# A change to a kernel

A Trainium2 kernel in raw Bass. Each change is traced through the code before it is run; then its result is given, and at the end why.

## The inputs

From the reference program:

~~~python
kernel_name = 'mk_dlrm_tower_d1_rec_r8_ca6f78'
~~~

The reference program's inputs, by name, type and shape:

~~~text
r_dense_features: float32 [2048, 128]
ids: int32 [2048, 26]
tbl_0: float32 [1000, 128]
tbl_1: float32 [12500, 128]
tbl_2: float32 [1250, 128]
tbl_3: float32 [125000, 128]
tbl_4: float32 [1250, 128]
tbl_5: float32 [1250, 128]
tbl_6: float32 [1250, 128]
tbl_7: float32 [1000, 128]
tbl_8: float32 [1000, 128]
tbl_9: float32 [12500, 128]
tbl_10: float32 [1000, 128]
tbl_11: float32 [1250, 128]
tbl_12: float32 [1250, 128]
tbl_13: float32 [1250, 128]
tbl_14: float32 [1250, 128]
tbl_15: float32 [1000, 128]
tbl_16: float32 [1250, 128]
tbl_17: float32 [12500, 128]
tbl_18: float32 [12500, 128]
tbl_19: float32 [1250, 128]
tbl_20: float32 [1250, 128]
tbl_21: float32 [1250, 128]
tbl_22: float32 [1000, 128]
tbl_23: float32 [1000, 128]
tbl_24: float32 [1250, 128]
tbl_25: float32 [1250, 128]
W_top1: float32 [607, 512]
b_top1: float32 [512]
W_top2: float32 [512, 256]
b_top2: float32 [256]
W_top3: float32 [256, 1]
~~~

## The kernel

This version passes the check below. Parts that the changes do not touch are left out, as marked.

~~~python
from contextlib import ExitStack
import concourse.bass as bass
from concourse import mybir
F32 = mybir.dt.float32
F32R = mybir.dt.float32r
I32 = mybir.dt.int32
ALU = mybir.AluOpType
ACT = mybir.ActivationFunctionType
P = 128
D = 128
QUAD = 32
J = P // QUAD
BANK = 512
BLOCK = 2
WIDE = BLOCK * P
E_RING = 8
X_SLOTS = 2
HOT_RING = 3
# ... lines 19 to 27 stand in the diff
    out = []
    for i, x in enumerate(positions):
        if out and x == out[-1][1] + out[-1][2]:
            out[-1][2] += 1
        else:
            out.append([i, x, 1])
    return out
def dlrm_kernel(nc, dense, ids, id_columns, tables, w1, b1, w2, b2, w3, out):
    B = dense.shape[0]
    TILES = B // P
    F = len(tables)
    V = F + 1
    C = V - 1
    PAIRS = V * C // 2
    N1, N2 = w2.shape
    M1, M2 = N1 // P, N2 // P
    CH = 3
    PC = PAIRS // CH
    assert PC * CH == PAIRS and PC <= P and sum(GROUPS) == TILES and B == P * TILES
    NH = len(HOT)
    BLOCKS = TILES // BLOCK
    assert len(HOT_TABLES) == BLOCKS and max(HOT_TABLES) == NH
    chunks = [tables[f].shape[0] // KR for f in HOT]
    assert all(tables[f].shape[0] == KR * n for f, n in zip(HOT, chunks))
    chunk_at = [sum(chunks[:i]) for i in range(NH + 1)]
    kinds = sorted(set(chunks))
    row_at = {n: sum(kinds[:k]) for k, n in enumerate(kinds)}
    slot_of = [sorted(HOT).index(f) for f in HOT]
    units = [(n, range(i, min(i + 2, HOT_TABLES[n]))) for n in range(BLOCKS) for i in range(0, HOT_TABLES[n], 2)]
    UNITS = len(units)
    units_to = [sum(m < n for m, _ in units) for n in range(BLOCKS + 1)]
    hot_groups, steps = [], []
    for u, (n, pair) in enumerate(units):
        for half, i in enumerate(pair):
            for c in range(0, chunks[i], HOT_WIDE):
                w = min(HOT_WIDE, chunks[i] - c)
                steps += [(len(hot_groups), k) for k in range(w)]
                hot_groups.append((u, half, i, c, w))
    STEPS, HOTS = len(steps), len(hot_groups)
    hots_to = [sum(x[0] < u for x in hot_groups) for u in range(UNITS + 1)]
    steps_to = [sum(chunks[i] for _, pair in units[:u] for i in pair) for u in range(UNITS + 1)]
    low_pieces = [(i, x, min(x + BANK, chunks[i] * D)) for i in range(NH) for x in range(0, chunks[i] * D, BANK)]
    lows_to = [sum(i < n for i, _, _ in low_pieces) for n in range(NH + 1)]
    first_use = {}
    for a, (u, half, i, c, w) in enumerate(hot_groups):
        first_use.setdefault(i, a)
    members = []
    for t in range(TILES):
# ... lines 76 to 81 stand in the diff
        ring_rows[k % E_RING] += len(m) - (0 in m)
        gathers_by.append(ring_rows[k % E_RING])
    XW = P * V
    first_pair = [g * C - g * (g - 1) // 2 for g in range(V)]
# ... lines 86 to 154 stand in the diff
            return ctx.enter_context(nc.sbuf_tensor(name, shape, dt))
        def sem(name):
            return ctx.enter_context(nc.semaphore(name))
        ident = sb("ident", [P, P])
        ids_sb = sb("ids_sb", [P, TILES * F], I32)
        row_of_i = sb("row_of_i", [P, sum(kinds)], I32)
        rows_in = sb("rows_in", [P, E_RING, GATHER_GROUP, D])
        vecs = sb("vecs", [P, X_SLOTS, XW])
        tab_hi = sb("tab_hi", [P, chunk_at[NH], D], F32R)
        tab_lo = sb("tab_lo", [P, chunk_at[NH], D], F32R)
        id_rows = sb("id_rows", [P, ID_RING, 2 * WIDE], I32)
        hots = sb("hots", [P, HOT_RING, HOT_WIDE, WIDE], F32R)
        picked = sb("picked", [P, 2, NH, WIDE])
        gram = sb("gram", [P, C * BLOCK * QUAD])
        pairs_row = sb("pairs_row", [P, J, PAIRS])
        pairs_col = sb("pairs_col", [P, CH, BLOCK, J, QUAD])
        dense_col = sb("dense_col", [P, 3, BLOCK, P])
        w1_dense = sb("w1_dense", [P, N1])
        w1_pairs = sb("w1_pairs", [P, CH, N1])
        w2_sb = sb("w2_sb", [P, M1, N2])
        w3_sb = sb("w3_sb", [P, M2])
        b1_sb = sb("b1_sb", [P, M1])
        b2_sb = sb("b2_sb", [P, M2])
        hidden = sb("hidden", [P, M1 + M2, WIDE])
        y_sb = sb("y_sb", [P, TILES])
        h1, h2 = hidden[:, 0:M1, :], hidden[:, M1:M1 + M2, :]
        flat = {"hidden": hidden[:, :, :].rearrange("p m n -> p (m n)"), "gram": gram[:, :],
                "w2": w2_sb[:, :, :].rearrange("p m n -> p (m n)"), "vecs1": vecs[:, 1, :],
                "pairs_row": pairs_row[:, :, :].rearrange("p j n -> p (j n)"),
                "w1_pairs": w1_pairs[:, :, :].rearrange("p c n -> p (c n)")}
        rooms = [("hidden", 0), ("gram", 0), ("w2", 0), ("vecs1", 0), ("vecs1", 1), ("vecs1", 2), ("pairs_row", 0),
                 ("w1_pairs", 0), ("hidden", 0), ("pairs_row", 0)][:NH]
        room_of = [name for name, _ in rooms]
        last_in = {name: max(i for i in range(NH) if room_of[i] == name) for name in room_of}
        stage = [flat[name][0:KR, n * chunks[i] * D:(n + 1) * chunks[i] * D] for i, (name, n) in enumerate(rooms)]
        w1_second = flat["hidden"][:, M1 * WIDE:M1 * WIDE + N1]
        assert M2 * WIDE == N1
        turn_ps = ctx.enter_context(nc.psum_tensor("turn_ps", [P, BANK], F32))
        gram_ps = [ctx.enter_context(nc.psum_tensor(f"gram_ps{i}", [P, BANK], F32)) for i in range(2)]
        mlp_ps = [ctx.enter_context(nc.psum_tensor(f"mlp_ps{i}", [P, BANK], F32)) for i in range(2)]
        pick_ps = [ctx.enter_context(nc.psum_tensor(f"pick_ps{i}", [P, BANK], F32)) for i in range(2)]
        row_of = ctx.enter_context(nc.psum_tensor("row_of", [P, sum(kinds)], F32))
        ids_landed = sem("ids_landed")
        landed = [sem(f"landed{s}") for s in range(E_RING)]
        dense_landed = [sem(f"dense_landed{s}") for s in range(2)]
        table_landed = [sem(f"table_landed{i}") for i in range(NH)]
        id_rows_landed = [sem(f"id_rows_landed{s}") for s in range(ID_RING)]
        weights_landed = sem("weights_landed")
# ... lines 203 to 205 left out
        gram_zero = sem("gram_zero")
# ... lines 207 to 209 left out
        table_lo = sem("table_lo")
        turned = sem("turned")
        turn_taken = sem("turn_taken")
        picks_placed = sem("picks_placed")
        hot_made = sem("hot_made")
        hot_used = sem("hot_used")
        pick_taken = sem("pick_taken")
        gram_done = sem("gram_done")
# ... lines 218 to 220 left out
        y_stored = sem("y_stored")
        WEIGHT_LOADS = 2 + CH + 4
        block = ctx.enter_context(nc.Block())
        def wait_taken(eng, number):
            eng.wait_ge(bank_taken[number % 2], number // 2 + 1)
        def slot_vecs(t):
            return vecs[:, t % X_SLOTS, :].rearrange("p (s v) -> p s v", v=V)
        def gram_of(g):
            return gram[:, 0:C * GROUPS[g] * QUAD].rearrange("p (f k q) -> p f k q", f=C, q=QUAD)
        def unit_ids(u):
            n, pair = units[u]
            lo, hi = sorted((HOT[pair[0]], HOT[pair[-1]]))
            return id_columns[lo:hi + 1:max(1, hi - lo), n * WIDE:(n + 1) * WIDE]
# ... lines 234 to 242 stand in the diff
            eng.dma_start(stage[i][KR_A:KR, :], rows[KR_A:KR, :]).then_inc(table_landed[i], 16)
        @block.sync
        def _(sp):
            sp.dma_start(ids_sb[:, :], ids.rearrange("(p t) f -> p (t f)", t=TILES)).then_inc(ids_landed, 16)
            def load_dense(t):
                k = group_at[t]
                if k >= E_RING:
                    sp.wait_ge(turned, k - E_RING + 1)
                sp.dma_start(rows_in[:, k % E_RING, 0, :],
                             dense.rearrange("(p t) d -> t p d", t=TILES)[t]).then_inc(dense_landed[t % 2], 16)
            def load_ids(u):
                if u >= ID_RING:
                    sp.wait_ge(hot_made, hots_to[u - ID_RING + 1])
                m = len(units[u][1])
# ... lines 257 to 262 stand in the diff
            load_ids(1)
            load_table(sp, 3)
            load_ids(2)
            load_table(sp, 5)
            load_table(sp, 6)
            load_dense(1)
            load_table(sp, 7)
            load_ids(3)
            for i in range(HOT_TABLES[1], NH):
                if room_of[i] in room_of[:i]:
                    sp.wait_ge(table_lo, lows_to[1 + max(k for k in range(i) if room_of[k] == room_of[i])])
                load_table(sp, i)
            load_ids(4)
            sp.dma_start(w1_dense[:, :], w1[0:D, :]).then_inc(weights_landed, 16)
            sp.dma_start(w3_sb[:, :], w3.rearrange("(k p) n -> p (k n)", p=P),
                         allow_slow_non_contiguous=True).then_inc(weights_landed, 16)
            sp.dma_start(b1_sb[:, :], b1.rearrange("(k p) -> p k", p=P),
                         allow_slow_non_contiguous=True).then_inc(weights_landed, 16)
            sp.dma_start(b2_sb[:, :], b2.rearrange("(k p) -> p k", p=P),
                         allow_slow_non_contiguous=True).then_inc(weights_landed, 16)
            sp.wait_ge(table_lo, lows_to[last_in["w2"] + 1])
            sp.dma_start(w2_sb[:, :, :], w2.rearrange("(k p) n -> p k n", p=P)).then_inc(weights_landed, 16)
# ... lines 285 to 300 stand in the diff
        @block.gpsimd
        def _(pool):
            nc.gpsimd.memset(ident[:, :], 0.0).then_inc(row_of_made, 1)
            pool.wait_ge(row_of_made, 1)
            nc.gpsimd.affine_select(out=ident[:, :], in_=ident[:, :], compare_op=ALU.not_equal, fill=1.0, base=0,
                                    pattern=[[-1, P]], channel_multiplier=1).then_inc(ident_ready, 1)
            for n in kinds:
                nc.gpsimd.iota(row_of_i[:, row_at[n]:row_at[n] + n], [[1, n]], base=0,
                               channel_multiplier=n).then_inc(row_of_made, 1)
            pool.wait_ge(ids_landed, 16)
            for t in range(TILES):
                for g, group in enumerate(members[t]):
                    k = group_at[t] + g
                    if k >= E_RING:
                        pool.wait_ge(turned, k - E_RING + 1)
                    for i, pos in enumerate(group):
# ... lines 317 to 319 left out
                        nc.gpsimd.indirect_dma_start(
                            rows_in[:, k % E_RING, i, :], None, tables[f],
                            bass.IndirectOffsetOnAxis(ap=ids_sb[:, t * F + f:t * F + f + 1], axis=0),
                        ).then_inc(landed[k % E_RING], 16)
        @block.tensor
        def _(pe):
            def take_bank(number):
                if number >= 2:
                    wait_taken(pe, number - 2)
                return number % 2
            def turn(t, g):
                k = group_at[t] + g
                pe.wait_ge(landed[k % E_RING], 16 * gathers_by[k])
                if g == 0:
                    pe.wait_ge(dense_landed[t % 2], 16 * (t // 2 + 1))
                if k >= 1:
                    pe.wait_ge(turn_taken, k)
                for i in range(len(members[t][g])):
# ... lines 338 to 370 stand in the diff
                                              flat[:, s * V + 1:(s + 1) * V], flat[:, s * V:s * V + C],
                                              start=True, stop=True)
                if q == QUAD // 2 - 1:
                    mm.then_inc(gram_done, 1)
            def rows(g, fill):
                w = GROUPS[g] * QUAD
                per = P // w
                if fill[0] == 0:
                    pe.wait_ge(gram_taken, 2 * (g_last[g] + 1))
                if g == 0 and fill[0] == 0:
                    pe.wait_ge(table_lo, lows_to[NH])
                b = take_bank(use_at["rows", g, fill])
                for i, f in enumerate(fill[::per]):
                    n = min(per, fill[-1] + 1 - f)
                    mm = nc.tensor.transpose(mlp_ps[b][0:n * w, i * P:(i + 1) * P],
                                             gram[:, f * w:(f + n) * w], ident[:, :])
                mm.then_inc(bank_full[b], 1)
            def pairs(g, c):
                w = GROUPS[g] * QUAD
                if c == 0:
                    wait_taken(pe, use_at["rows", g, FILLS[-1]])
                    wait_taken(pe, use_at["rows", g, FILLS[-2]])
                b = take_bank(use_at["pairs", g, c])
                for j in range(J):
                    mm = nc.tensor.transpose(mlp_ps[b][0:PC, j * w:(j + 1) * w],
                                             pairs_row[0:w, j, c * PC:(c + 1) * PC], ident[0:w, 0:w])
                mm.then_inc(bank_full[b], 1)
            def layer1(g, m):
                n = GROUPS[g] * P
                if g == 0 and m == 0:
                    pe.wait_ge(w1_added, 1)
                    pe.wait_ge(weights_landed, 16 * WEIGHT_LOADS)
                if m == 0:
                    pe.wait_ge(turn_taken, group_at[g_last[g]] + 1)
                    wait_taken(pe, use_at["pairs", g, CH - 1])
                    wait_taken(pe, use_at["pairs", g, CH - 2])
                b = take_bank(use_at["layer1", g, m])
                nc.tensor.matmul(mlp_ps[b][:, 0:n], w1_dense[:, m * P:(m + 1) * P],
                                 dense_col[:, g % 3, 0:GROUPS[g], :].rearrange("p k s -> p (k s)"),
                                 start=True, stop=False)
                for c in range(CH):
                    mm = nc.tensor.matmul(
                        mlp_ps[b][:, 0:n], w1_pairs[0:PC, c, m * P:(m + 1) * P],
                        pairs_col[0:PC, c, 0:GROUPS[g], :, :].rearrange("p k j q -> p (k j q)"),
                        start=False, stop=(c == CH - 1))
                mm.then_inc(bank_full[b], 1)
            def layer2(g, m):
                n = GROUPS[g] * P
                b = take_bank(use_at["layer2", g, m])
                for k in range(M1):
                    wait_taken(pe, use_at["layer1", g, k])
                    mm = nc.tensor.matmul(mlp_ps[b][:, 0:n], w2_sb[:, k, m * P:(m + 1) * P], h1[:, k, 0:n],
                                          start=(k == 0), stop=(k == M1 - 1))
                mm.then_inc(bank_full[b], 1)
            def layer3(g, _):
                b = take_bank(use_at["layer3", g, 0])
                for m in range(M2):
                    wait_taken(pe, use_at["layer2", g, m])
                for k in range(GROUPS[g]):
                    for m in range(M2):
# ... lines 431 to 451 stand in the diff
            number = use_at["rows", g, fill]
            b = number % 2
            eng.wait_ge(bank_full[b], number // 2 + 1)
            for k, f in enumerate(fill):
                i, n = divmod(k, per)
                src = mlp_ps[b][n * w:(n + 1) * w, i * P:(i + 1) * P].rearrange("p (j v) -> p j v", j=J)
                op = copy(pairs_row[0:w, :, first_pair[f]:first_pair[f] + C - f], src[:, :, f:C])
            op.then_inc(bank_taken[b], 1)
        @block.vector
        def _(dve):
            def bank_ready(number):
                dve.wait_ge(bank_full[number % 2], number // 2 + 1)
                return number % 2
            def low_half(i, _):
                dve.wait_ge(table_landed[i], 32)
                low = tab_lo[0:KR, chunk_at[i]:chunk_at[i + 1], :].rearrange("p c d -> p (c d)")
                for n in range(lows_to[i], lows_to[i + 1]):
                    _, x, y = low_pieces[n]
                    dve.wait_ge(hi_shown, n + 1)
                    nc.vector.tensor_tensor(low[:, x:y], stage[i][:, x:y], mlp_ps[n % 2][0:KR, 0:y - x],
                                            ALU.subtract).then_inc(table_lo, 1)
            def hot(a):
                u, half, i, c, w = hot_groups[a]
                if a == hots_to[u]:
                    dve.wait_ge(id_rows_landed[u % ID_RING], 16 * (u // ID_RING + 1))
                if a >= HOT_RING:
                    dve.wait_ge(hot_used, a - HOT_RING + 1)
                at = id_half(u, half) * WIDE
                row = row_at[chunks[i]] + c
                nc.vector.tensor_tensor(
                    hots[0:KR, a % HOT_RING, 0:w, :],
                    id_rows[0:KR, u % ID_RING, at:at + WIDE].unsqueeze(1).to_broadcast([KR, w, WIDE]),
                    row_of[0:KR, row:row + w].unsqueeze(2).to_broadcast([KR, w, WIDE]),
                    ALU.is_equal).then_inc(hot_made, 1)
            def take_products(t, h):
                g = group_of[t]
                k = t - g_first[g]
                dve.wait_ge(gram_done, 2 * t + h + 1)
                nc.vector.tensor_copy(
                    gram_of(g)[:, :, k, QUAD // 2 * h:QUAD // 2 * (h + 1)],
                    gram_ps[h][:, 0:QUAD // 2 * C].rearrange("p (q f) -> p f q", f=C),
                ).then_inc(gram_taken, 1)
            def rows(g, fill):
                if rows_on_dve(fill):
                    take_rows(dve, nc.vector.tensor_copy, g, fill)
            def pairs(g, c):
                w = GROUPS[g]
                b = bank_ready(use_at["pairs", g, c])
                nc.vector.tensor_copy(
# ... lines 501 to 514 stand in the diff
                        share[name](x, y)
            dve.wait_ge(row_of_made, 1 + len(kinds))
            nc.vector.tensor_copy(row_of[:, :], row_of_i[:, :]).then_inc(row_of_ready, 1)
            for h in range(2):
                nc.vector.memset(gram_ps[h][:, :], 0.0).then_inc(gram_zero, 1)
            dve.wait_ge(row_of_ready, 1)
            low_half(0, 0)
# ... lines 522 to 535 stand in the diff
                act.wait_ge(table_landed[i], 32)
                high = tab_hi[0:KR, chunk_at[i]:chunk_at[i + 1], :].rearrange("p c d -> p (c d)")
                nc.scalar.copy(high, stage[i]).then_inc(table_hi, 1)
                act.wait_ge(table_hi, i + 1)
                for n in range(lows_to[i], lows_to[i + 1]):
                    _, x, y = low_pieces[n]
                    if n >= 2:
                        act.wait_ge(table_lo, n - 1)
                    nc.scalar.copy(mlp_ps[n % 2][0:KR, 0:y - x], high[:, x:y]).then_inc(hi_shown, 1)
            def take_pick(u):
                n, pair = units[u]
                act.wait_ge(hot_used, hots_to[u + 1])
                if n >= 2:
                    act.wait_ge(picks_placed, BLOCK * (n - 1))
                a, b = slot_of[pair[0]], slot_of[pair[-1]]
                assert b >= a
# ... lines 552 to 569 stand in the diff
                for i, pos, n in runs(members[t][g]):
                    op = nc.scalar.copy(slot[:, :, pos:pos + n],
                                        turn_ps[:, i * P:(i + n) * P].rearrange("p (v s) -> p s v", v=n))
# ... lines 573 to 580 stand in the diff
                    at = slot_of[HOT.index(features[i])]
                    op = nc.scalar.copy(slot_vecs(t)[:, :, pos:pos + m],
                                        picked[:, n % 2, at:at + m, k * P:(k + 1) * P].rearrange("p v s -> p s v"))
                if which[-1] == units_to[n + 1] - units_to[n] - 1:
                    op.then_inc(picks_placed, 1)
            def rows(g, fill):
                if not rows_on_dve(fill):
                    if g == 0:
                        act.wait_ge(table_lo, lows_to[last_in["pairs_row"] + 1])
                    take_rows(act, nc.scalar.copy, g, fill)
            def bank_ready(number):
                act.wait_ge(bank_full[number % 2], number // 2 + 1)
                return number % 2
            def layer1(g, m):
                n = GROUPS[g] * P
                if g == 0 and m == 0:
                    act.wait_ge(table_lo, lows_to[last_in["hidden"] + 1])
                    act.wait_ge(weights_landed, 16 * WEIGHT_LOADS)
                    act.wait_ge(w1_added, 1)
                b = bank_ready(use_at["layer1", g, m])
                nc.scalar.activation(h1[:, m, 0:n], mlp_ps[b][:, 0:n], ACT.Relu,
                                     bias=b1_sb[:, m:m + 1]).then_inc(bank_taken[b], 1)
            def layer2(g, m):
                n = GROUPS[g] * P
                b = bank_ready(use_at["layer2", g, m])
                nc.scalar.activation(h2[:, m, 0:n], mlp_ps[b][:, 0:n], ACT.Relu,
                                     bias=b2_sb[:, m:m + 1]).then_inc(bank_taken[b], 1)
            def layer3(g, _):
                b = bank_ready(use_at["layer3", g, 0])
# ... lines 610 to 616 stand in the diff
                        share[name](x, y)
            for i in ACT_LOADS:
# ... lines 619 to 639 stand in the diff
    from concourse.bass_utils import run_bass_kernel_spmd
    nc = bacc.Bacc("TRN2", target_bir_lowering=False, num_devices=1)
    arrays = {}
    def dram_in(name, a):
        a = np.ascontiguousarray(a)
        arrays[name] = a
        return nc.dram_tensor(name, a.shape, mybir.dt.from_np(a.dtype), kind="ExternalInput").ap()
    ids = np.asarray(inputs["ids"])
    B, F = ids.shape
    tiles = B // P
    dense = dram_in("dense", inputs["r_dense_features"])
    ids_ap = dram_in("ids", ids)
# ... lines 652 to 658 left out
~~~

## The check

Each version is built for the chip and then run in the instruction-level simulator with its race detector on. The run must end, and the outputs must be finite and agree with the reference within bounds. A version can fail by a data race, a semaphore race, a deadlock, NaN or inf, wrong values, a read of memory that it has not written, or a refusal by the build. The simulator fills memory that was never written with NaN and refuses most reads of bytes that still belong to an earlier tile.

## Change 1, to the kernel above

~~~diff
--- before.py
+++ after.py
@@ -19,9 +19,12 @@
 HOT_WIDE = 4
 ID_RING = 3
 GATHER_GROUP = 4
+HOT_STEP = 0.295
+LATE = 0.4
+TABLE_AT = (6.0, 3.1)
 ACT_LOADS = [0, 2, 4]
 HOT = [0, 7, 8, 10, 15, 22, 23, 24, 6]
-HOT_TABLES = [8, 8, 8, 9, 8, 9, 8, 9]
+HOT_TABLES = [8, 9, 9, 9, 9, 9, 9, 9]
 GROUPS = [2, 2, 2, 2, 2, 2, 2, 1, 1]
 KR, KR_A = 125, 112
 def runs(positions):
@@ -76,6 +79,7 @@
         arrive = [0] + [f + 1 for f in range(F) if f not in HOT[:HOT_TABLES[t // BLOCK]]]
         members.append([arrive[g:g + GATHER_GROUP] for g in range(0, len(arrive), GATHER_GROUP)])
     group_at = [sum(len(m) for m in members[:t]) for t in range(TILES)]
+    group_of_turn = [(t, g) for t in range(TILES) for g in range(len(members[t]))]
     ring_rows = [0] * E_RING
     gathers_by = []
     for k, m in enumerate(m for tile in members for m in tile):
@@ -86,69 +90,178 @@
     g_first = [sum(GROUPS[:g]) for g in range(len(GROUPS))]
     g_last = [g_first[g] + GROUPS[g] - 1 for g in range(len(GROUPS))]
     group_of = [g for g, w in enumerate(GROUPS) for _ in range(w)]
-    BURSTS = 4
-    AHEAD = 1
-    def steps_after(t, i):
-        n, k = divmod(t * BURSTS + i + 1 + AHEAD, BLOCK * BURSTS)
-        here, then = steps_to[units_to[min(n + 1, BLOCKS)]], steps_to[units_to[min(n + 2, BLOCKS)]]
-        return here + (then - here) * k // (BLOCK * BURSTS)
-    def mixed(picks, others):
-        out = []
-        for n, piece in enumerate(others):
-            out += [piece] + picks[-(-len(picks) * n // len(others)):-(-len(picks) * (n + 1) // len(others))]
-        return out if others else list(picks)
-    TURN_AFTER = [0, 1, 1, 2, 3, 3]
+    QUARTERS = 4
     ROWS_FILL = 8
     FILLS = [range(r, min(r + ROWS_FILL, C)) for r in range(0, C, ROWS_FILL)]
-    rows_of = lambda g: [("rows", g, r) for r in FILLS]
     rows_on_dve = lambda fill: (FILLS.index(fill) - len(FILLS)) % 2 == 1
-    pairs_of = lambda g: [("pairs", g, c) for c in range(CH)]
-    layer1_of = lambda g: [("layer1", g, m) for m in range(M1)]
-    layer2_of = lambda g: [("layer2", g, m) for m in range(M2)]
-    layer3_of = lambda g: [("layer3", g, 0)]
-    after = {(t, i): [] for t in range(TILES) for i in range(BURSTS)}
-    before = {t: [] for t in range(TILES + 1)}
-    late = {part: [] for part in ("layer1", "layer2", "layer3")}
-    for i in range(HOT_TABLES[1], NH):
-        after[0, 1 + 2 * (i - HOT_TABLES[1])] += [("table", i, 0)]
-    after[2, 0] += [("w1_add", 0, 0)]
-    for g, e in enumerate(g_last[:-1]):
-        after[e + 1, 0] += rows_of(g)[:2]
-        after[e + 1, 1] += rows_of(g)[2:]
-        after[e + 1, 2] += pairs_of(g)[:1]
-        after[e + 1, 3] += pairs_of(g)[1:]
-        layers = layer1_of(g) + layer2_of(g) + layer3_of(g)
-        start, end = BURSTS * (e + 2), BURSTS * (g_last[g + 1] + 1) + 2
-        for n, part in enumerate(layers):
-            t, i = divmod(start + (end - start) * n // len(layers), BURSTS)
-            if t < TILES:
-                after[t, i].append(part)
+    row_pieces = [[("rows", g, r) for r in FILLS] + [("pairs", g, c) for c in range(CH)] for g in range(len(GROUPS))]
+    layer_pieces = [[("layer1", g, m) for m in range(M1)] + [("layer2", g, m) for m in range(M2)] + [("layer3", g, 0)]
+                    for g in range(len(GROUPS))]
+    def planned():
+        order, put = [], {}
+        pe, act, dve, pool = 8.0, 8.0, 3.0, 3.5
+        bank_free, banks = [0.0, 0.0], 0
+        turn_free, gram_free, pick_free = 0.0, [0.0, 0.0], [0.0, 0.0]
+        landed, turned, hot_at, done = [], [], {}, {}
+        turns = [(t, g) for t in range(TILES) for g in range(len(members[t]))]
+        prods = [(t, i) for t in range(TILES) for i in range(QUARTERS)]
+        rows, layers = [x for g in row_pieces for x in g], [x for g in layer_pieces for x in g]
+        picks = list(range(HOTS))
+        to_place = [(t, x) for t in range(TILES)
+                    for x in ([range(0, units_to[t // BLOCK + 1] - units_to[t // BLOCK])] if t % BLOCK else
+                              [range(0, units_to[t // BLOCK + 1] - units_to[t // BLOCK] - 1),
+                               range(units_to[t // BLOCK + 1] - units_to[t // BLOCK] - 1,
+                                     units_to[t // BLOCK + 1] - units_to[t // BLOCK])])]
+        if True:
+            to_place = [(0, range(x, x + 1)) for x in range(units_to[1])] + [x for x in to_place if x[0] > 0]
+        def append(piece, at):
+            order.append(piece)
+            put[piece] = at
+        def shown(i):
+            return TABLE_AT[0] + TABLE_AT[1] * i
+        def low(i, dve, act):
+            for _ in range(lows_to[i + 1] - lows_to[i]):
+                dve = max(dve, act) + 0.65
+            return dve
+        def high(i, act):
+            return max(act, shown(i)) + 1.04 + 0.3 * (lows_to[i + 1] - lows_to[i])
+        lo_at = {}
+        for i in range(2):
+            act = high(i, act)
+            if i == 0:
+                dve = low(0, dve, act)
+                for a in range(HOT_RING):
+                    dve += hot_groups[a][4] * HOT_STEP + 0.05
+                    hot_at[a] = dve
             else:
-                late[part[0]].append(part)
-    g = len(GROUPS) - 1
-    before[TILES] = (mixed(late["layer1"], rows_of(g)) + mixed(late["layer2"], pairs_of(g))
-                     + mixed(late["layer3"], layer1_of(g)) + layer2_of(g) + layer3_of(g))
-    def between(t, i):
-        picks = [("pick", t, s) for s in range(steps_after(t, i - 1), steps_after(t, i))]
-        turns = [("turn", t + 1, g) for g in range(len(members[t + 1])) if TURN_AFTER[g] == i
-                 ] if t + 1 < TILES else []
-        return mixed(picks, mixed(after[t, i], turns))
-    def at_first():
-        out = []
-        n = steps_after(0, -1)
-        table_after = {chunk_at[i] - 3 * HOT_WIDE: i for i in range(2, HOT_TABLES[1])}
-        assert max(table_after) < n
-        for s in range(n):
-            out.append(("pick", 0, s))
-            out += [("table", table_after[s], 0)] if s in table_after else []
-            out += [("turn", 0, g) for g in range(len(members[0]))
-                    if s + 1 == n * (4 * len(members[0]) + 6 * (g + 1)) // (10 * len(members[0]))]
-        return out
+                dve = low(1, dve, act)
+            lo_at[i] = dve
+        w1_waits = True
+        while prods or layers or picks or rows:
+            k = len(landed)
+            while k < len(turns) and (k < E_RING or k - E_RING < len(turned)):
+                t, g = turns[k]
+                pool = max(pool, turned[k - E_RING] if k >= E_RING else 0.0) + 1.247 * len([x for x in members[t][g] if x])
+                landed.append(pool + 2.2)
+                k += 1
+            while to_place:
+                t, x = to_place[0]
+                u = units_to[t // BLOCK] + x[-1]
+                if ("took", u) not in done or t >= X_SLOTS and ("products", t - X_SLOTS, QUARTERS - 1) not in put:
+                    break
+                append(("place", t, x), act)
+                act = max(act, done["took", u], done[("products", t - X_SLOTS)] if t >= X_SLOTS else 0.0) + 0.25 + 0.3 * len(x)
+                done["placed", t] = act
+                to_place.pop(0)
+            ready = []
+            if len(turned) < len(landed):
+                t, g = turns[len(turned)]
+                old = group_of[t] - 3
+                if (t < X_SLOTS or ("products", t - X_SLOTS, QUARTERS - 1) in put) and \
+                        (g or old < 0 or ("layer1", old, M1 - 1) in put):
+                    ready.append((max(landed[len(turned)] + LATE, turn_free), 0, ("turn", t, g)))
+            if prods:
+                t, i = prods[0]
+                last = group_at[t] + len(members[t]) - 1
+                g = group_of[t]
+                if len(turned) > last and not any(x[0] == t for x in to_place) and \
+                        (i != 1 or t != g_first[g] or g == 0 or row_pieces[g - 1][len(FILLS) - 1] in put):
+                    ready.append((max(done["turn", last], done["placed", t], gram_free[i // 2] if i % 2 == 0 else 0.0), 1,
+                                  ("products", t, i)))
+            if rows:
+                piece = rows[0]
+                g, n = piece[1], row_pieces[piece[1]].index(piece)
+                free = bank_free[banks % 2]
+                if ("products", g_last[g], QUARTERS - 1) in put and (
+                        n != len(FILLS) or g == 0 or ("layer1", g - 1, M1 - 1) in put):
+                    if n == 0:
+                        free = max(free, done["taken", g_last[g]])
+                    if n == len(FILLS):
+                        free = max(free, done["rows", g])
+                    ready.append((free, 2, piece))
+            if layers:
+                piece = layers[0]
+                g = piece[1]
+                free = bank_free[banks % 2]
+                if row_pieces[g][-1] in put:
+                    need = {"layer1": ("pairs", g), "layer2": ("layer1", g), "layer3": ("layer2", g)}[piece[0]]
+                    ready.append((max(free, done[need]), 3, piece))
+            if picks:
+                a = picks[0]
+                u, half, i, c, w = hot_groups[a]
+                n = units[u][0]
+                ends = a + 1 == hots_to[u + 1]
+                if (not ends or n < 2 or all(x[0] >= BLOCK * (n - 1) for x in to_place)) and i in lo_at:
+                    at = max(hot_at[a], lo_at[i] if first_use[i] == a else 0.0)
+                    if a == hots_to[u]:
+                        at = max(at, pick_free[u % 2])
+                    was_pick = bool(order) and [x for x in order if x[0] not in ("place", "table")][-1:] and \
+                        [x for x in order if x[0] not in ("place", "table")][-1][0] == "pick"
+                    ready.append((at, 4 if was_pick else -1, ("pick", 0, a)))
+            assert ready, (order[-20:], to_place[:3])
+            now = [x for x in ready if x[0] <= pe + 0.05]
+            at, _, piece = min(now, key=lambda x: x[1]) if now else min(ready, key=lambda x: x[0])
+            name, x, y = piece
+            pe = max(pe, at)
+            append(piece, pe)
+            if name == "turn":
+                turns_n = len(members[x][y])
+                pe += 0.107 * turns_n + 0.05
+                turned.append(pe)
+                act = max(act, pe) + (0.27 if y == 0 else 0.0) + 0.2 + 0.13 * turns_n + 0.15 * (len(runs(members[x][y])) - 1)
+                turn_free = done["turn", group_at[x] + y] = act
+            elif name == "products":
+                pe += 0.78
+                prods.pop(0)
+                if y % 2:
+                    dve = gram_free[y // 2] = max(dve, pe) + 0.6
+                    done["taken", x] = dve
+                done["products", x] = pe
+            elif name == "pick":
+                u, half, i, c, w = hot_groups[y]
+                pe += 0.242 * w
+                picks.pop(0)
+                if y + HOT_RING < HOTS:
+                    dve = max(dve, pe) + hot_groups[y + HOT_RING][4] * HOT_STEP + 0.05
+                    hot_at[y + HOT_RING] = dve
+                if y + 1 == hots_to[u + 1]:
+                    act = max(act, pe) + 0.6
+                    done["took", u] = pick_free[u % 2] = act
+                for i in range(2, NH):
+                    if first_use[i] == y + HOT_RING:
+                        append(("table", i, 0), act)
+                        act = high(i, act)
+                        dve = low(i, dve, act)
+                        lo_at[i] = dve
+            else:
+                b = banks % 2
+                banks += 1
+                wide = GROUPS[x] / 2
+                if name == "rows":
+                    pe += 0.6 if wide == 1 else 0.35
+                    rows.pop(0)
+                    if rows_on_dve(y):
+                        dve = bank_free[b] = max(dve, pe) + 0.205 * len(y)
+                    else:
+                        act = bank_free[b] = max(act, pe) + 0.21 * len(y)
+                    done["rows", x] = max(done.get(("rows", x), 0.0), bank_free[b])
+                elif name == "pairs":
+                    pe += 0.5
+                    rows.pop(0)
+                    dve = bank_free[b] = done["pairs", x] = max(dve, pe) + 0.45
+                else:
+                    pe += {"layer1": 1.75, "layer2": 1.75, "layer3": 0.9}[name] * (wide if wide == 1 else 0.56)
+                    layers.pop(0)
+                    act = bank_free[b] = done[name, x] = max(act, pe) + 0.47
+        return order, put, pe, pool
+    order, put, _, _ = planned()
     use_at = {}
-    for t in range(TILES + 1):
-        for piece in before[t] + [x for i in range(BURSTS) for x in after.get((t, i), [])]:
-            if piece[0] not in ("table", "w1_add"):
-                use_at[piece] = len(use_at)
+    for piece in order:
+        if piece[0] in ("rows", "pairs", "layer1", "layer2", "layer3"):
+            use_at[piece] = len(use_at)
+    at_order = {piece: n for n, piece in enumerate(order)}
+    w1_add_at = at_order["rows", 0, FILLS[0]]
+    order.insert(w1_add_at, ("w1_add", 0, 0))
     ctx = ExitStack()
     with ctx:
         def sb(name, shape, dt=F32):
@@ -234,9 +347,6 @@
         def id_half(u, half):
             pair = units[u][1]
             return 1 - half if HOT[pair[0]] > HOT[pair[-1]] else half
-        def units_shown(t):
-            s = min(STEPS, steps_after(t, BURSTS - 1)) - 1
-            return min(UNITS, hot_groups[min(HOTS - 1, steps[s][0] + HOT_RING)][0] + 1)
         def load_table(eng, i):
             rows = tables[HOT[i]].rearrange("(p c) d -> p (c d)", c=chunks[i])
             eng.dma_start(stage[i][0:KR_A, :], rows[0:KR_A, :]).then_inc(table_landed[i], 16)
@@ -257,6 +367,9 @@
                 sp.dma_start(id_rows[:, u % ID_RING, 0:m * WIDE].rearrange("p (m n) -> p m n", m=m),
                              unit_ids(u).unsqueeze(0).to_broadcast([P, m, WIDE])
                              ).then_inc(id_rows_landed[u % ID_RING], 16)
+            def load_w1_second(_):
+                sp.wait_ge(table_lo, lows_to[last_in["hidden"] + 1])
+                sp.dma_start(w1_second, w1[D + PAIRS:2 * D + PAIRS, :]).then_inc(weights_landed, 16)
             load_ids(0)
             load_table(sp, 1)
             load_dense(0)
@@ -285,16 +398,11 @@
             sp.wait_ge(table_lo, lows_to[last_in["w1_pairs"] + 1])
             for c in range(CH):
                 sp.dma_start(w1_pairs[0:PC, c, :], w1[D + c * PC:D + (c + 1) * PC, :]).then_inc(weights_landed, 16)
-            u = 5
-            for t in range(TILES):
-                while u < units_shown(t):
-                    load_ids(u)
-                    u += 1
-                if t == 1:
-                    sp.wait_ge(table_lo, lows_to[last_in["hidden"] + 1])
-                    sp.dma_start(w1_second, w1[D + PAIRS:2 * D + PAIRS, :]).then_inc(weights_landed, 16)
-                if t + 2 < TILES:
-                    load_dense(t + 2)
+            later = [(at_order["pick", 0, max(0, hots_to[u - ID_RING + 1] - 1 - HOT_RING)], load_ids, u) for u in range(5, UNITS)]
+            later += [(at_order[("turn",) + group_of_turn[max(0, group_at[t] - E_RING)]], load_dense, t) for t in range(2, TILES)]
+            later += [(at_order["table", NH - 1, 0], load_w1_second, 0)]
+            for _, load, x in sorted(later, key=lambda x: x[0]):
+                load(x)
             wait_taken(sp, use_at["layer3", len(GROUPS) - 1, 0])
             sp.dma_start(out.rearrange("(p t) n -> p (t n)", t=TILES), y_sb[:, :]).then_inc(y_stored, 16)
             sp.wait_ge(y_stored, 16)
@@ -338,33 +446,33 @@
                     mm = nc.tensor.transpose(turn_ps[:, i * P:(i + 1) * P],
                                              rows_in[:, k % E_RING, i, :], ident[:, :])
                 mm.then_inc(turned, 1)
-            def pick(s):
-                a, k = steps[s]
+            def pick(_, a):
                 u, half, i, c0, w = hot_groups[a]
-                c = c0 + k
-                if first_use[i] == a and k == 0:
+                if first_use[i] == a:
                     pe.wait_ge(table_lo, lows_to[i + 1])
                     pe.wait_ge(table_hi, i + 1)
-                if half == 0 and c == 0 and u >= 2:
+                if a == hots_to[u] and u >= 2:
                     pe.wait_ge(pick_taken, u - 1)
-                if k == 0:
-                    pe.wait_ge(hot_made, a + 1)
+                pe.wait_ge(hot_made, a + 1)
                 out = pick_ps[u % 2][:, half * WIDE:(half + 1) * WIDE]
-                nc.tensor.matmul(out, tab_hi[0:KR, chunk_at[i] + c, :], hots[0:KR, a % HOT_RING, k, :],
-                                 start=(c == 0), stop=False)
-                mm = nc.tensor.matmul(out, tab_lo[0:KR, chunk_at[i] + c, :], hots[0:KR, a % HOT_RING, k, :],
-                                      start=False, stop=(c == chunks[i] - 1))
-                if k == w - 1:
-                    mm.then_inc(hot_used, 1)
+                for k in range(w):
+                    c = c0 + k
+                    nc.tensor.matmul(out, tab_hi[0:KR, chunk_at[i] + c, :], hots[0:KR, a % HOT_RING, k, :],
+                                     start=(c == 0), stop=False)
+                    mm = nc.tensor.matmul(out, tab_lo[0:KR, chunk_at[i] + c, :], hots[0:KR, a % HOT_RING, k, :],
+                                          start=False, stop=(c == chunks[i] - 1))
+                mm.then_inc(hot_used, 1)
             def products(t, i):
                 flat = vecs[:, t % X_SLOTS, :]
-                h, q0 = divmod(i * QUAD // BURSTS, QUAD // 2)
+                h, q0 = divmod(i * QUAD // QUARTERS, QUAD // 2)
+                if t == 0 and i == 0:
+                    pe.wait_ge(gram_zero, 2)
                 if i == 0:
                     pe.wait_ge(turn_taken, group_at[t] + len(members[t]))
                     pe.wait_ge(picks_placed, t + 1)
                 if t >= 1 and q0 == 0:
                     pe.wait_ge(gram_taken, 2 * (t - 1) + h + 1)
-                for q in range(q0, q0 + QUAD // BURSTS):
+                for q in range(q0, q0 + QUAD // QUARTERS):
                     for j in range(J):
                         s = QUAD * j + QUAD // 2 * h + q
                         mm = nc.tensor.matmul(gram_ps[h][QUAD * j:QUAD * j + C, q * C:(q + 1) * C],
@@ -431,21 +539,14 @@
                         mm = nc.tensor.matmul(mlp_ps[b][:, k:k + 1], h2[:, m, k * P:(k + 1) * P], w3_sb[:, m:m + 1],
                                               start=(m == 0), stop=(m == M2 - 1))
                 mm.then_inc(bank_full[b], 1)
-            share = {"pick": lambda t, s: pick(s), "turn": turn, "rows": rows, "pairs": pairs, "layer1": layer1,
+            share = {"pick": pick, "turn": turn, "products": products, "rows": rows, "pairs": pairs, "layer1": layer1,
                      "layer2": layer2, "layer3": layer3}
             def do_share(pieces):
                 for name, x, y in pieces:
                     if name in share:
                         share[name](x, y)
             pe.wait_ge(ident_ready, 1)
-            do_share(at_first())
-            pe.wait_ge(gram_zero, 2)
-            for t in range(TILES):
-                do_share(before[t])
-                for i in range(BURSTS):
-                    products(t, i)
-                    do_share(between(t, i))
-            do_share(before[TILES])
+            do_share(order)
         def take_rows(eng, copy, g, fill):
             w = GROUPS[g] * QUAD
             per = P // w
@@ -501,14 +602,16 @@
                     pairs_col[0:PC, c, 0:w, :, :].rearrange("p k j q -> p j k q"),
                     mlp_ps[b][0:PC, 0:J * w * QUAD].rearrange("p (j k q) -> p j k q", j=J, q=QUAD),
                 ).then_inc(bank_taken[b], 1)
-            def pick(t, s):
-                a, k = steps[s]
-                if k == hot_groups[a][4] - 1 and a + HOT_RING < HOTS:
+            def pick(_, a):
+                if a + HOT_RING < HOTS:
                     hot(a + HOT_RING)
+            def products(t, i):
+                if i % 2:
+                    take_products(t, i // 2)
             def w1_add(_, __):
                 dve.wait_ge(weights_landed, 16 * WEIGHT_LOADS)
                 nc.vector.tensor_tensor(w1_dense[:, :], w1_dense[:, :], w1_second, ALU.add).then_inc(w1_added, 1)
-            share = {"pick": pick, "rows": rows, "pairs": pairs, "table": low_half, "w1_add": w1_add}
+            share = {"pick": pick, "products": products, "rows": rows, "pairs": pairs, "table": low_half, "w1_add": w1_add}
             def do_share(pieces):
                 for name, x, y in pieces:
                     if name in share:
@@ -522,14 +625,7 @@
             for a in range(HOT_RING):
                 hot(a)
             low_half(1, 0)
-            do_share(at_first())
-            for t in range(TILES):
-                do_share(before[t])
-                for i in range(BURSTS):
-                    do_share(between(t, i))
-                    if (i + 1) % (BURSTS // 2) == 0:
-                        take_products(t, i // (BURSTS // 2))
-            do_share(before[TILES])
+            do_share(order)
         @block.scalar
         def _(act):
             def high_half(i, _):
@@ -552,18 +648,18 @@
                 nc.scalar.copy(picked[:, n % 2, a:b + 1:max(1, b - a), :],
                                pick_ps[u % 2][:, 0:len(pair) * WIDE].rearrange("p (m n) -> p m n", n=WIDE)
                                ).then_inc(pick_taken, 1)
-            def pick(t, s):
-                u = hot_groups[steps[s][0]][0]
-                if s + 1 == steps_to[u + 1]:
+            def pick(_, a):
+                u = hot_groups[a][0]
+                if a + 1 == hots_to[u + 1]:
                     take_pick(u)
-                    if units[u][0] == 0 and u >= 1:
-                        place_picked(0, range(u - 1, u))
+            def slot_free(t):
+                if t == 1:
+                    act.wait_ge(table_lo, lows_to[last_in["vecs1"] + 1])
+                if t >= X_SLOTS:
+                    act.wait_ge(gram_done, 2 * (t - X_SLOTS + 1))
             def take_turned(t, g):
                 g_of, slot = group_of[t], slot_vecs(t)
-                if t >= X_SLOTS and g == 0:
-                    act.wait_ge(gram_done, 2 * (t - X_SLOTS + 1))
-                if t == 1 and g == 0:
-                    act.wait_ge(table_lo, lows_to[last_in["vecs1"] + 1])
+                slot_free(t)
                 act.wait_ge(turned, group_at[t] + g + 1)
                 if g == 0:
                     nc.scalar.copy(dense_col[:, g_of % 3, t - g_first[g_of], :], turn_ps[:, 0:P])
@@ -573,8 +669,7 @@
                 op.then_inc(turn_taken, 1)
             def place_picked(t, which):
                 n, k = divmod(t, BLOCK)
-                if not which:
-                    return
+                slot_free(t)
                 act.wait_ge(pick_taken, units_to[n] + which[-1] + 1)
                 features = sorted(HOT[i] for u in which for i in units[units_to[n] + u][1])
                 for i, pos, m in runs([f + 1 for f in features]):
@@ -610,7 +705,7 @@
                 nc.scalar.copy(y_sb[:, g_first[g]:g_first[g] + GROUPS[g]],
                                mlp_ps[b][:, 0:GROUPS[g]]).then_inc(bank_taken[b], 1)
             share = {"pick": pick, "turn": take_turned, "layer1": layer1, "layer2": layer2, "layer3": layer3,
-                     "rows": rows, "table": high_half}
+                     "rows": rows, "table": high_half, "place": place_picked}
             def do_share(pieces):
                 for name, x, y in pieces:
                     if name in share:
@@ -619,21 +714,7 @@
                 load_table(nc.scalar, i)
             high_half(0, 0)
             high_half(1, 0)
-            do_share(at_first())
-            place_picked(0, range(units_to[1] - 1, units_to[1]))
-            for t in range(TILES):
-                do_share(before[t])
-                placed = 0
-                for i in range(BURSTS):
-                    do_share(between(t, i))
-                    if 1 <= i < BURSTS - 1 and t + 1 < TILES:
-                        n, k = divmod(t + 1, BLOCK)
-                        done = units_to[n + 1] - units_to[n]
-                        if not k:
-                            done = sum(steps_to[u + 1] <= steps_after(t, i) for u in range(units_to[n], units_to[n + 1]))
-                        place_picked(t + 1, range(placed, done))
-                        placed = done
-            do_share(before[TILES])
+            do_share(order)
 def kernel(**inputs):
     import numpy as np
     import concourse.bacc as bacc
~~~

### Trace

1. The hunks in order.
 - Constants: `HOT_TABLES` goes from `[8, 8, 8, 9, 8, 9, 8, 9]` to `[8, 9, 9, 9, 9, 9, 9, 9]`; three timing numbers are added.
 - `group_of_turn` is added beside `group_at`.
 - Schedule: `steps_after`, `mixed`, `after`, `before` and `at_first` go; `planned()` builds one list `order`, from which `use_at` (the `mlp_ps` bank numbering) and `at_order` follow.
 - `units_shown` goes.
 - SP gains `load_w1_second` (reads `w1`, writes `hidden`, increments `weights_landed`); its tail becomes a sorted list `later`.
 - PE: `pick` takes a whole hot group; `products` holds the `gram_zero` wait; `do_share(order)`.
 - DVE: `products` calls `take_products`; `hot` follows each pick; `do_share(order)`.
 - ACT: `pick` per group, `slot_free` in both writers of `vecs`, "place" pieces, `do_share(order)`.

2. Values that follow from `HOT_TABLES`. There are 8 entries and the maximum is 9, with NH = len(HOT) = 9, so `assert len(HOT_TABLES) == BLOCKS and max(HOT_TABLES) == NH` holds (GROUPS sums to 16 tiles, BLOCKS 8). Block 0 has pairs (0,1), (2,3), (4,5), (6,7): 4 units. Blocks 1 to 7 have those and (8,): 5 units each. UNITS = 4 + 35 = 39. Table 8 (feature 6) is now first used in block 1, where before it was in block 3.

3. Are all new operands of `take_pick` legal under the new pairs? `slot_of` for HOT order is 0, 2, 3, 4, 5, 6, 7, 8, 1. Pairs give (0,2), (3,4), (5,6), (7,8), (1,1), all with b >= a, which meets `assert b >= a`. The copy reads PSUM on ScalarE and writes SBUF, which is allowed.

4. Does the planner emit a "table" piece for every i from 2 to 8? It runs `for i in range(2, NH): if first_use[i] == y + HOT_RING: append(("table", i, 0), act)`. With y going through every hot group from 0, a first use of 3 or more is met. Tables 0 and 1 hold enough chunks: the old `table_after` keyed `chunk_at[2] - 3 * HOT_WIDE` against s from 0, so a passing version needs chunk_at[2] >= 12, which is at least three groups. So ("table", 8, 0) enters `order`, three picks before table 8's first use in block 1. `at_order["table", NH - 1, 0]` therefore has a key and `later` can be built.

5. Does someone load table 8? The consumers are `act.wait_ge(table_landed[i], 32)` in `high_half` and `dve.wait_ge(table_landed[i], 32)` in `low_half`. The 32 comes from two DMAs of 16 in `load_table`. The callers are:
 - ACT: `for i in ACT_LOADS` with `[0, 2, 4]`, through `load_table(nc.scalar, i)`.
 - SP, literal: `load_table(sp, 1)`, then 3, 5, 6 and 7.
 - SP, loop: `for i in range(HOT_TABLES[1], NH):` with the `room_of` wait and `load_table(sp, i)`.
Before the change the loop ran over range(8, 9), so it loaded table 8 into the room `hidden`. After it, HOT_TABLES[1] is 9 and NH is 9, so range(9, 9) is empty. The loop stands between two hunks (old lines 263 to 284 are printed without a change), and no hunk adds another call.

6. Could the unprinted lines hold one? In the Pool block three lines lie inside the loop over positions of a gather group; nothing printed there suggests a table load. The semaphore lines left out are declarations. The SP and ACT bodies are all printed or in the diff. The list `later` contains only `load_ids`, `load_dense` and `load_w1_second`. So `table_landed[8]` has no increment and stays at 0.

7. What is reached before that? ACT does `high_half(0)`, `high_half(1)`, then the order: tables 2 to 7 arrive by their own loads. Stage rooms for 2 to 7 are `w2`, `vecs1` three times, `pairs_row`, `w1_pairs`; their loads need no wait on table 8. PE picks in block 0 proceed with `hot_used`, `hot_made`, `pick_taken`. On reaching ("table", 8, 0), ACT stops at `table_landed[8] >= 32`, and DVE stops in `low_half(8)` at the same value.

8. What else hangs on it? PE, at the first group of table 8, waits `table_lo >= lows_to[9]` and `table_hi >= 9`, neither of which comes. SP at `load_w1_second` waits `lows_to[last_in["hidden"] + 1]`; last_in["hidden"] is 8, so this is lows_to[9] as well. Thus `weights_landed`, `w1_added` and every later layer are cut off. No other engine writes these semaphores, so the stop is permanent on every schedule.

9. Could an earlier race show itself? `products(0, 0)` waits `gram_zero` 2 before its first matmul, and `picks_placed` t + 1 and `turn_taken` before reading `vecs`. `place_picked` now calls `slot_free(t)`: for t = 1 it waits the low halves of `vecs1`, and for t >= 2 `gram_done` of tile t - 2, so writes over a slot follow its readers. `hots` slot reuse is held by `hot_used, a - HOT_RING + 1`.

10. PSUM. `pick_ps[u % 2]` reuse waits `pick_taken, u - 1` at the first group of a unit. While tables still use `mlp_ps` for the high halves, PE's first use of a bank is in `rows(0, ...)`, which waits `table_lo >= lows_to[NH]`. Given step 8 this wait never opens, so the bank hand-over cannot collide either.

11. Could the build fail in the planner first? `assert ready` needs a piece to offer. Turns are limited by `landed`, placement follows `took`, and picks are held only at a unit's end by older blocks' placements, which the products of older tiles release. The planner assumes table 8 appears at `TABLE_AT[0] + TABLE_AT[1] * i`, so it does not notice the lost load. No refusal is visible.

12. Weighing. The lost load of table 8 is certain on every schedule: three engines and SP wait for ever, early in block 1. The races looked at are closed by printed waits, and the unprinted parts of the planner's success are a small remaining doubt. The forecast is that the run stops as a deadlock.

Verdict before the run: it deadlocks (chance of passing: 3 in 100).

### Result

The version deadlocked.

~~~text
DeadlockException: Deadlock detected!
simulate(): machine quiescent with 39 timeline(s) still parked — deadlock:
  core 0 I-1724: parked on SemWait { wait: SyncWait { sync_type: semaphore, id: 131, ant_name: Some("table_lo"), wait_mode: sem_ge_imm, wait_value: Some(20), wait_reg: None }, receive_overhead_ns: 29 }
  core 0 I-417: parked on SemWait { wait: SyncWait { sync_type: semaphore, id: 132, ant_name: Some("turned"), wait_mode: sem_ge_imm, wait_value: Some(13), wait_reg: None }, receive_overhead_ns: 8 }
  core 0 I-5937: parked on SemWait { wait: SyncWait { sync_type: semaphore, id: 123, ant_name: Some("weights_landed"), wait_mode: sem_ge_imm, wait_value: Some(144), wait_reg: None }, receive_overhead_ns: 7 }
  core 0 I-6581: parked on SemWait { wait: SyncWait { sync_type: semaphore, id: 140, ant_name:
~~~

## Trying a fix

Step 5 found the empty `range(HOT_TABLES[1], NH)`, but the parked lines show a second fault. By its number I-5937 is likely DVE, where only `w1_add` waits `weights_landed` 144, that is 16 times 9. I-1724, likely PE, then waits `table_lo` 20, `lows_to[NH]`, in `rows`. The last line is cut at its name. `planned()` puts block 0's first rows, and so `w1_add`, ahead of `("table", 8, 0)`, while both need table 8's low half; `load_w1_second` needs it too. Loading the table alone would leave that cycle. A repair must load table 8 and order its piece before the first rows. Starting the loop at `HOT_TABLES[0]` gives range(8, 9); a planner condition keeps bank use, `at_order` and `later` in agreement, which moving the piece afterwards would not.

~~~diff
--- before.py
+++ after.py
@@ -173,5 +173,5 @@
                 g, n = piece[1], row_pieces[piece[1]].index(piece)
                 free = bank_free[banks % 2]
-                if ("products", g_last[g], QUARTERS - 1) in put and (
+                if ("products", g_last[g], QUARTERS - 1) in put and ("table", NH - 1, 0) in put and (
                         n != len(FILLS) or g == 0 or ("layer1", g - 1, M1 - 1) in put):
                     if n == 0:
@@ -382,5 +382,5 @@
             load_table(sp, 7)
             load_ids(3)
-            for i in range(HOT_TABLES[1], NH):
+            for i in range(HOT_TABLES[0], NH):
                 if room_of[i] in room_of[:i]:
                     sp.wait_ge(table_lo, lows_to[1 + max(k for k in range(i) if room_of[k] == room_of[i])])
~~~

Table 8 is loaded once its room `hidden` is free after `lows_to[1]`, and its halves precede `w1_add` and every `mlp_ps` use by PE. The planner can still advance: block 1 picks have n below 2, so none waits for a placement, and they emit the table piece. SP entries sorted before `load_w1_second` depend only on earlier pieces. The remaining risk is a fault in the new schedule hidden until now. Chance of passing: 77 in 100.

The patched version passed the check.

The pass confirms that the load together with the planner condition ends the deadlock; neither hunk ran alone, and the patched version was not run on a chip. Both waits get their producers, so both faults are cured; group 0's rows now stand behind `("table", 8, 0)`. "which moving the piece afterwards would not" is too strong: done before `use_at`, a move keeps them in agreement.

## Why change 1 failed

The rule comes from the code: in-order waits form a cycle when a piece stands on one engine's list ahead of the piece that, directly or through other engines and DMAs, produces what it waits for, so a chip would hang too. Previously the first rows of group 0 and `w1_add` stood at `after[2, 0]`, behind table 8 at `after[0, 1]`, and the load range began at 8. The lost load's rule: a count that no instruction raises never opens its wait.

The trace in hindsight. The outcome came partly by another cause: step 5 found a real lost load, sufficient to hang, but DVE stopped earlier. Step 7 is false: "DVE stops in `low_half(8)` at the same value"; DVE stands in `w1_add`, since the waits of PE and ACT for `weights_landed` 144 come behind waits that had not opened. Its ACT half, "ACT stops at `table_landed[8] >= 32`", is false too: with four fills, `rows` of group 0 at `FILLS[0]` is ACT's and precedes ("table", 8, 0), and ACT cannot pass its `bank_full` wait, because PE never fills that bank. Step 8 is false on place: "PE, at the first group of table 8"; PE stops before that pick, in `rows` of group 0. Step 12's "early in block 1" is false on place too: PE and DVE stop at the work of group 0, and table 8 is the last unit of block 1. Its SP wait is right, and with `w1_add` it closes the ring, which no step traced. Step 11 saw no refusal; the program was built, which settles that. Step 6 leaned on left-out lines for the absence of another load. The patched version has the load, through the range from 8.

To carry over. When a planner replaces a hand-placed order, follow each engine's list for a wait whose producer, directly or through other engines and DMAs, depends on a piece later on that same list; when a count constant changes, re-evaluate every range that is built from it.
